# A change to a kernel

A Trainium2 kernel in raw Bass. Each change is traced through the code before it is run; then its result is given, and at the end why.

## The inputs

From the reference program:

~~~python
kernel_name = 'mk_perceiver_d1_seqx_r4_9c2898'
~~~

The reference program's inputs, by name, type and shape:

~~~text
x: float32 [16, 64, 1024]
ctx_4096: float32 [16, 1024, 1024]
L0_xattn_x1_scale: float32 [1]
L0_xattn_x1_zp: float32 [1]
L0_xattn_x2_scale: float32 [1]
L0_xattn_x2_zp: float32 [1]
L0_attn_Wqkv: float32 [1024, 1088]
L0_attn_Wo: float32 [1024, 1024]
L0_ffn_weight: float32 [1024, 1024]
L0_ffn_bias: float32 [1024]
L0_ffn_gate_w: float32 [8, 1024]
L0_ffn_in_channel_scale: float32 [8, 1024]
L0_ffn_out_channel_scale: float32 [8, 1024]
~~~

## The kernel

This version passes the check below. Parts that the changes do not touch are left out, as marked.

~~~python
from contextlib import ExitStack
import numpy as np
import concourse.bass as bass
from concourse import mybir
F32 = mybir.dt.float32
F16 = mybir.dt.float16
BF16 = mybir.dt.bfloat16
U8 = mybir.dt.uint8
FP8 = mybir.dt.float8e4
I16 = mybir.dt.int16
I32 = mybir.dt.int32
ALU = mybir.AluOpType
ACT = mybir.ActivationFunctionType
AX = mybir.AxisListType
P = 128
B, S, H = 16, 64, 1024
TILES = B * S // P
NH, D = 32, 32
NQKV = NH * D + 2 * D
KT = H // P
E = 8
HALF = 512
EPS = 1e-5
NEG_INF = -1e30
SCALE = float(D) ** -0.5
C_W, C_LN, C_ATT, C_XS = 256.0, 1024.0, 16.0, 16.0
ITEMS = 8
BLOCK = 32
RING = 4
BRING = 6
XBUFS = 4
BASE = 1024.0
BASE_PAIR = float(np.array([0x64006400], np.uint32).view(np.float32)[0])
def bias_factors():
    base = 2.0 ** (-2.0 ** (-(np.log2(NH) - 3)))
    slopes = (base ** np.arange(1, NH + 1, dtype=np.float64)).astype(np.float32)
    slopes = slopes.reshape(2, 2, 2, 2, 2).transpose(2, 0, 3, 1, 4).reshape(2, NH // 2)
    pos = np.arange(S, dtype=np.float32)
    d = pos[None, :] - pos[:, None]
    mask = np.where(d <= 0, np.float32(0), np.float32(NEG_INF)).astype(np.float32)
    return np.concatenate([np.repeat(slopes, S, axis=0), np.tile(d, (2, 1)), np.tile(mask, (2, 1))], axis=1)
class Step:
    def __init__(self, i):
        self.i = i
        self.next = i + 1 < TILES
    def is_step(self, *steps):
        return self.i in steps
    def use(self, name):
        return TURNS[name, self.i - (name not in ("T10", "T11", "Tk")) + 2 * (name == "T0")]
    def bank(self, name):
        return self.use(name) % 2
    def turn(self, name):
        return self.use(name) // 2
def turns():
    def of(t, names):
        return [(n, t) for n in names.split()]
# ... lines 57 to 69 left out
TURNS = turns()
class Chain:
    def __init__(self, e, sem):
        self.e, self.sem, self.n = e, sem, 0
    def link(self, ins):
        ins.then_inc(self.sem, 1)
        self.n += 1
        self.e.wait_ge(self.sem, self.n)
def run_steps(entry, step_0, step_1, opening, burst, closing):
    entry()
    step_0(Step(0))
    step_1(Step(1), Step(2))
    burst(Step(2))
    for i in range(3, TILES - 1):
        opening(Step(i))
        burst(Step(i))
    closing(Step(TILES - 1), Step(TILES), Step(TILES + 1))
def at_least(e, sem, value):
    if value > 0:
        e.wait_ge(sem, value)
def build(nc, x, context, wqkv, wo, w_t, bias, quant_in, small_in, scales_in, out):
    ctx = ExitStack()
    with ctx:
        def sb(name, shape, dt):
            return ctx.enter_context(nc.sbuf_tensor(name, shape, dt))
        def sem(name):
            return ctx.enter_context(nc.semaphore(name))
# ... lines 97 to 99 left out
        sgn = sb("sgn", [P, KT, H], FP8)
# ... lines 101 to 127 left out
        X = [sb(f"X{k}", [P, H], F32) for k in range(XBUFS)]
        XL = sb("XL", [P, H], F32)
# ... lines 130 to 133 left out
        XS = [sb(f"XS_{p}", [P, KT, P], F16) for p in ("hi", "lo")]
        ln2T = sb("ln2T", [P, KT, P], F32)
# ... lines 136 to 141 left out
        PT = [sb(f"PT_{p}", [P, 2, HALF], F16) for p in ("hi", "lo")]
        tok = sb("tok", [P, H], F32)
# ... lines 144 to 154 left out
        C = ctx.enter_context(nc.psum_tensor("C", [P, 2, HALF], F32))
        T = ctx.enter_context(nc.psum_tensor("T", [P, 2, HALF], F32))
        R = ctx.enter_context(nc.psum_tensor("R", [P, 4, HALF], F32))
# ... lines 158 to 208 left out
        s_xl2 = sem("s_xl2")
        s_x2b = sem("s_x2b")
        s_T2 = sem("s_T2")
        s_rl = sem("s_rl")
# ... lines 213 to 217 left out
        s_xs = sem("s_xs")
        s_xshi = sem("s_xshi")
        s_os = sem("s_os")
        s_ose = sem("s_ose")
        s_ffn = sem("s_ffn")
        s_fe = sem("s_fe")
        s_y = sem("s_y")
        s_xslo = sem("s_xslo")
        s_end = sem("s_end")
        s_free = [sem(f"s_free{k}") for k in range(2)]
        s_dve = sem("s_dve")
# ... lines 229 to 236 left out
        def uses(t, c):
            return t * 2 + c // RING + (2 if t > 1 else 0)
        def weight_uses(kind):
            return uses(1, ITEMS - 1) + {"wo": 1, "ffn": 2}[kind]
        def weight_piece(k):
            return ring[:, k, :].rearrange("p (k n) -> p k n", k=2)
        def piece(t, h, b):
            return t * 4 + 2 * h + b
        def heads(h, b):
            return Pr[:, b, h * HALF:(h + 1) * HALF]
        def by_head(h, b):
            return heads(h, b).rearrange("p (g k) -> p g k", k=S)
        def of_heads(h, b):
            return mx[:, b, 8 * h:8 * h + 8]
        def to_heads(h, b):
            return of_heads(h, b).unsqueeze(2).broadcast_to([P, 8, S])
        def scores_to(t, h):
            return R[:, 2:4, :] if t in (0, 1, TILES - 1) and h == 1 else R[:, 0:2, :]
        def subtract_max(e, t, h, b):
            e.wait_ge(s_mx, piece(t, h, b) + 1)
            e.tensor_tensor(by_head(h, b), by_head(h, b), to_heads(h, b), ALU.subtract)\
                .then_inc(s_sub[b], 1)
        def attT_half(part, h):
            return attT[part][:, 4 * h:4 * h + 4, :].rearrange("p g (b t) -> p b g t", b=2)
        scales_raw = [X[2 + k][0:4 * E, :] for k in range(2)]
        def project_to(m, n):
            if m == TILES - 2:
                return C[:, n, :]
            return C[:, 1 - n, :] if m == 0 else R[:, n, :]
        def query_to(i, n):
            return C[:, 1 - n, :] if i == 1 else R[:, 2 + n, :]
        def ffn_to(t, n):
            return C[:, n, :] if t == TILES - 2 else R[:, 2 + n, :]
        def outscale_to(t):
            return R[:, 2:4, :] if t == TILES - 2 else R[:, 0:2, :]
        last_sums = (R[:, 2, :], C[:, 0, 0:HALF // 2], C[:, 1, 0:HALF // 2])
        last_cols = (slice(0, HALF), slice(HALF, 3 * HALF // 2), slice(3 * HALF // 2, H))
        last_rows = (slice(0, 2), slice(2, 4), slice(4, KT))
        def last_scales(c):
            return R[:, 3, :] if c == 2 else T[:, Step(TILES).bank(f"is{c}"), 0:HALF // 2]
        block = ctx.enter_context(nc.Block())
        @block.sync
        def _(e):
            def load_piece(slot, use, dst, src):
                at_least(e, s_rf[slot], use)
                e.dma_start(dst, src).then_inc(s_ld[slot], 16)
            def load_context(t, first, count):
                for c in range(first, first + count):
                    pair, b = divmod(c, 2)
                    src = ctx_v[t * 2 + b:t * 2 + b + 1, :, 2 * pair:2 * pair + 2, :]
                    load_piece(c % RING, uses(t, c),
                               ring[:, c % RING, :].rearrange("p (k n) -> p k n", k=2),
                               src.rearrange("o p k n -> (o p) k n"))
            def turn_over(t):
                e.wait_ge(s_a, t + 1)
                at_least(e, s_ctx, t * 4)
                e.dma_start_transpose(out=aT[:, :, :], in_=a16[:, :]).then_inc(s_aT, 16)
            e.dma_start(quant[:, :], quant_in).then_inc(s_quant, 16)
            def loads(t):
                load_context(t, 0, 4)
                if t == 0:
                    e.dma_start(X[1][:, :], x_v[1]).then_inc(s_x[1], 16)
                load_context(t, 4, 2)
                if t == 3:
                    turn_over(t)
                if t == 0:
                    for k in range(2):
                        e.dma_start(scales_raw[k], scales_in[:, k, :]).then_inc(s_scales, 16)
                load_context(t, 6, 2)
                if t > 3:
                    turn_over(t)
            loads(0)
            for k in range(KT):
                e.dma_start(wqkv_raw[k], wqkv_v[:, k, :]).then_inc(s_lw[k], 16)
            loads(1)
            e.wait_ge(s_prep, 3)
            e.dma_start(X[2][:, :], x_v[2]).then_inc(s_x[0], 16)
            for k in range(KT // 2):
                load_piece(k, weight_uses("wo"), weight_piece(k), wo_v[:, 2 * k:2 * k + 2, :])
            for k in range(KT // 2):
                load_piece(k, weight_uses("ffn"), weight_piece(k), wt_v[:, 2 * k:2 * k + 2, :])
            load_context(2, 0, 4)
            e.dma_start(bias_sb[:, :], bias.rearrange("(o n) -> o n", o=1).broadcast_to([P, H]))\
                .then_inc(s_bias, 16)
            load_context(2, 4, 2)
            turn_over(2)
            load_context(2, 6, 2)
            for t in range(3, TILES):
                loads(t)
            def store(t, cols):
                e.dma_start(out_v[t, :, cols], X[t % XBUFS][:, cols]).then_inc(s_out, 16)
            e.wait_ge(s_y, (TILES - 1) * 2)
            store(TILES - 2, slice(0, H))
            for n in range(2):
                e.wait_ge(s_y, (TILES - 1) * 2 + n + 1)
                store(TILES - 1, last_cols[n])
            e.wait_ge(s_end, 1)
            store(TILES - 1, last_cols[2])
            e.wait_ge(s_out, 16 * (TILES + 2))
        dq = 1.0 / (C_W * C_LN)
        @block.gpsimd
        def _(e):
# ... lines 339 to 352 left out
            def inv_std(k, t):
                e.wait_ge(s_st[k], t + 1)
                link(e.tensor_tensor(rstd[k][:, 0:1], mv[k][:, 1:2], consts[:, 1:2], ALU.add))
                e.tensor_tensor(rstd[k][:, 1:2], rstd[k][:, 0:1], consts[:, 0:1], ALU.pow)\
                    .then_inc(s_rstd[k], 1)
            def with_row_sum(t):
                e.wait_ge(s_row, t + 1)
                x_t = X[t % XBUFS]
                e.tensor_tensor(x_t[:, :], x_t[:, :], rowsum[:, 1:2].broadcast_to([P, H]), ALU.add)\
                    .then_inc(s_xc, 1)
            def with_bias(m):
                if m == 0:
                    e.wait_ge(s_bias, 16)
                e.wait_ge(s_xl2, m + 1 + (m == TILES - 1))
                x_m = X[m % XBUFS]
                e.tensor_tensor(x_m[:, :], x_m[:, :], bias_sb[:, :], ALU.add).then_inc(s_x2b, 1)
            def total(t, n):
                cols, x_t = slice(n * HALF, (n + 1) * HALF), X[t % XBUFS]
                e.wait_ge(s_fe, t * 2 + n + 1)
                if n == 0:
                    e.wait_ge(s_x2b, t + 1)
                e.tensor_tensor(x_t[:, cols], x_t[:, cols], XL[:, cols], ALU.add).then_inc(s_y, 1)
            def normalize(t, h, b):
                e.wait_ge(s_rcp, piece(t, h, b) + 1)
                e.tensor_tensor(by_head(h, b), by_head(h, b), to_heads(h, b), ALU.mult).then_inc(s_nrm, 1)
            def entry():
                inv_std(0, 0)
                with_row_sum(0)
                inv_std(0, 1)
                with_row_sum(1)
            def step_0(s):
                inv_std(1, 0)
                subtract_max(e, 0, 0, 0)
                subtract_max(e, 0, 0, 1)
# ... lines 387 to 422 left out
            def burst(s):
                if not s.is_step(2):
                    inv_std(2, s.i - 1)
                if s.next:
                    with_row_sum(s.i + 1)
                subtract_max(e, s.i, 0, 1)
                normalize(s.i, 0, 0)
                normalize(s.i, 0, 1)
            def closing(s, last, end):
# ... lines 432 to 434 left out
                inv_std(1, t)
                normalize(m, 1, 1)
                with_bias(m - 1)
                total(m - 1, 0)
                total(m - 1, 1)
                subtract_max(e, t, 0, 1)
                normalize(t, 0, 0)
                normalize(t, 0, 1)
                subtract_max(e, t, 1, 1)
                normalize(t, 1, 0)
                normalize(t, 1, 1)
                inv_std(2, m)
                with_bias(m)
                inv_std(2, t)
                with_bias(t)
                total(m, 0)
                total(m, 1)
                x_t = X[t % XBUFS]
                for n in range(2):
                    cols = last_cols[n]
                    e.wait_ge(s_fe, t * 2 + n + 1)
                    e.tensor_tensor(x_t[:, cols], x_t[:, cols], XL[:, cols], ALU.add).then_inc(s_y, 1)
            run_steps(entry, step_0, step_1, opening, burst, closing)
        @block.scalar
        def _(e):
            def hi_part(dst, src, scale, done):
                e.activation(dst, src, ACT.Identity, scale=scale).then_inc(done, 1)
            def load_x(t):
                if t < XBUFS:
                    e.wait_ge(s_prep, 3)
                else:
                    e.wait_ge(s_out, 16 * (t - XBUFS + 1))
                e.dma_start(X[t % XBUFS][:, :], x_v[t]).then_inc(s_x[t % 2], 16)
            def conv(t, c):
                slot, use = c % RING, uses(t, c)
                e.wait_ge(s_ld[slot], (use + 1) * 16)
                before = (t - 1) * 4 + 4 if c < 2 else (t - 1) * 4 + c // 2 + 1
                at_least(e, s_ctx, before if c < BRING else t * 4 + 1)
                e.activation(b8[:, c % BRING, :], ring[:, slot, :], ACT.Identity, scale=qR2,
                             bias=qZ2).then_inc(s_rf[slot], 1)
            def wqkv_hi(first, count):
                for k in range(first, first + count):
                    e.wait_ge(s_lw[k], 16)
                    e.activation(Wqkv[0][:, k, :], wqkv_raw[k], ACT.Identity, scale=C_W).then_inc(s_whi, 1)
            def wo_hi(k):
                e.wait_ge(s_ld[k], (weight_uses("wo") + 1) * 16)
                if k == 0:
                    e.wait_ge(s_wlo, KT)
                e.activation(Wo[0][:, 2 * k:2 * k + 2, :], weight_piece(k), ACT.Identity, scale=C_W)\
                    .then_inc(s_whi, 1)
            def sign(k):
                e.wait_ge(s_ld[k], (weight_uses("ffn") + 1) * 16)
                e.activation(sgn[:, 2 * k:2 * k + 2, :], weight_piece(k), ACT.Sign, scale=1.0,
                             saturate=False).then_inc(s_rf[k], 1)
            def exp(t, h, b):
                e.wait_ge(s_sub[b], t * 2 + h + 1)
                e.activation(heads(h, b), heads(h, b), ACT.Exp).then_inc(s_exp, 1)
            def outscale_copy(s):
                t = s.i - 2
                e.wait_ge(s_os, t + 1)
                e.wait_ge(s_T2, t * 2 + 2)
                if t == TILES - 1:
                    e.wait_ge(s_y, t * 2)
                e.activation(XL[:, :], outscale_to(t).rearrange("p a n -> p (a n)"), ACT.Identity)\
                    .then_inc(s_ose, 1)
            def store(s):
                t = s.i - 2
                e.wait_ge(s_y, t * 2 + 2)
                e.dma_start(out_v[t:t + 1].rearrange("o p h -> (o p) h"), X[t % XBUFS][:, :])\
                    .then_inc(s_out, 16)
            def pt_hi(s, h, b):
                n = piece(s.i - 1, h, b)
                e.wait_ge(s_PT, n + 1)
                at_least(e, s_pv, n - 1)
                hi_part(PT[0][:, b, :], T[:, s.bank(f"PT{h}{b}"), :], 1.0, s_pthi)
            def o_hi(s, h):
                m = s.i - 1
                e.wait_ge(s_pv, m * 4 + 2 * h + 2)
                if h == 0:
                    at_least(e, s_wolow, m)
                else:
                    at_least(e, s_wo, m * 2)
                e.activation(attT_half(0, h), T[:, s.bank(f"O{h}"), :]
                             .rearrange("p (b g t) -> p b g t", b=2, t=S),
                             ACT.Identity, scale=C_ATT).then_inc(s_ohi, 1)
            def t1_hi(s, c):
                e.wait_ge(s_T1, s.i * 2 + c + 1)
                if c == 0:
                    at_least(e, s_qT, s.i * 2)
                hi_part(T16[0][:, 4 * c:4 * c + 4, :].rearrange("p k t -> p (k t)"),
                        T[:, s.bank(f"T1{c}"), :], C_LN, s_t1hi)
            def k_copy(s):
                e.wait_ge(s_kv, s.i + 1)
                at_least(e, s_Tk, s.i)
                e.activation(k_sb[:, :].rearrange("p (r d) -> p r d", r=4),
                             C[:, 0, 0:D].unsqueeze(1).broadcast_to([P, 4, D]), ACT.Identity,
                             scale=dq).then_inc(s_k, 1)
            def v_copy(s):
                e.wait_ge(s_kv, s.i + 1)
                at_least(e, s_pv, (s.i - 1) * 4)
                hi, _ = vbd[s.i % 2]
                for b in range(2):
                    for h in range(2):
                        last = e.activation(hi[h * S:(h + 1) * S, b, h * D:(h + 1) * D],
                                            C[b * S:(b + 1) * S, 0, D:2 * D], ACT.Identity, scale=dq)
                last.then_inc(s_vhi, 1)
            def t2_copy(s, c):
                m = s.i - 1
                e.wait_ge(s_T2, m * 2 + c + 1)
                hi_part(ln2T[:, 4 * c:4 * c + 4, :].rearrange("p k t -> p (k t)"),
                        T[:, s.bank(f"T2{c}"), :], 1.0, s_free[s.bank(f"T2{c}")])
            def q_hi(s, c):
                e.wait_ge(s_qT, s.i * 2 + c + 1)
                at_least(e, s_sc, s.i * 2)
                hi_part(qT[0][:, :, 4 * c:4 * c + 4, :].rearrange("p b g t -> p b (g t)"),
                        query_to(s.i, c).rearrange("p (b q) -> p b q", b=2), dq, s_qhi)
            def k_hi(s):
                e.wait_ge(s_Tk, s.i + 1)
                if s.is_step(0):
                    e.wait_ge(s_const, 16)
                at_least(e, s_sc, s.i * 2)
                for j in range(2):
                    last = e.activation(kbd[0][:, :, j * S:(j + 1) * S],
                                        T[:, s.bank("Tk"), 0:P].rearrange("p (b k) -> p b k", b=2),
                                        ACT.Identity, scale=pair_sb[:, j:j + 1])
                last.then_inc(s_khi, 1)
            def t0_copy(s):
                bank = s.bank("T0")
                e.wait_ge(s_T0, s.i + 2)
                at_least(e, s_ctx, s.i * 4 + 4)
                e.activation(aT[:, :, :].rearrange("p k t -> p (k t)"), T[:, bank, :].bitcast(F16),
                             ACT.Identity).then_inc(s_free[bank], 1)
            def router_exp(s):
                m = s.i - 1
                e.wait_ge(s_nmx, m + 1)
                e.activation(rt[:, E:2 * E], rl[:, 0:E], ACT.Exp, bias=rs[:, 0:1]).then_inc(s_rexp, 1)
            def rt_copy(s):
                m = s.i - 1
                e.wait_ge(s_rT, m + 1)
                at_least(e, s_os, m)
                hi_part(rT[:, :], T[0:4 * E, s.bank("rT"), :].bitcast(F16)[:, 0:P], 1.0,
                        s_free[s.bank("rT")])
            def xs_hi(s, c):
                m = s.i - 1
                e.wait_ge(s_xs, m * 2 + c + 1)
                if c == 0:
                    at_least(e, s_ffn, m * 2)
                hi_part(XS[0][:, 4 * c:4 * c + 4, :], ln2T[:, 4 * c:4 * c + 4, :], 1.0, s_xshi)
# ... lines 583 to 588 left out
            def entry():
                conv(0, 0)
                conv(0, 1)
                conv(0, 2)
                t0_copy(Step(-1))
                conv(0, 3)
                conv(0, 4)
                conv(0, 5)
# ... lines 597 to 721 left out
            def closing(s, last, end):
# ... lines 723 to 741 left out
                exp(t, 0, 1)
                q_hi(s, 1)
                exp(t, 1, 0)
                pt_hi(last, 0, 0)
                pt_hi(last, 0, 1)
                exp(t, 1, 1)
                o_hi(last, 0)
                pt_hi(last, 1, 0)
                pt_hi(last, 1, 1)
                t2_copy(s, 0)
                t2_copy(s, 1)
                o_hi(last, 1)
                router_exp(s)
                rt_copy(s)
                xs_hi(s, 0)
                xs_hi(s, 1)
                outscale_copy(last)
                t2_copy(last, 0)
                t2_copy(last, 1)
                router_exp(last)
                rt_copy(last)
                e.wait_ge(s_ffn, t * 2)
                for c, rows in enumerate(last_rows):
                    e.wait_ge(s_xs, t * 2 + c + 1)
                    hi_part(XS[0][:, rows, :], ln2T[:, rows, :], 1.0, s_xshi)
                outscale_copy(end)
            run_steps(entry, step_0, step_1, opening, burst, closing)
        @block.vector
        def _(e):
            chain = Chain(e, s_dve)
            link = chain.link
            def lo_part(dst, src, hi, scale, done):
                if scale == 1.0:
                    e.tensor_tensor(dst, src, hi, ALU.subtract).then_inc(done, 1)
                else:
                    e.scalar_tensor_tensor(dst, src, scale, hi, ALU.mult, ALU.subtract)\
                        .then_inc(done, 1)
            e.memset(bfill[:, 0:BRING * H // 2], BASE_PAIR).then_inc(s_fill, 1)
            e.wait_ge(s_quant, 16)
            link(e.reciprocal(qR2, qS2))
            link(e.tensor_scalar(qZ2s, qZ2, BASE, None, ALU.add))
            e.tensor_tensor(qS12, qS1, qS2, ALU.mult).then_inc(s_prep, 1)
            e.wait_ge(s_prep, 1)
            link(e.reciprocal(qR1, qS1))
            link(e.tensor_scalar(zi32[:, :], qZ1, 0.0, 255.0, ALU.max, ALU.min))
            link(e.tensor_copy(qZi, zi32[:, :]))
# ... lines 788 to 797 left out
            def wqkv_lo(first, count):
                for k in range(first, first + count):
                    e.wait_ge(s_whi, k + 1)
                    lo_part(Wqkv[1][:, k, :], wqkv_raw[k], Wqkv[0][:, k, :], C_W, s_wlo)
            def wo_lo(k):
                e.wait_ge(s_whi, KT + k + 1)
                hi, lo = (w[:, 2 * k:2 * k + 2, :] for w in Wo)
                lo_part(lo, weight_piece(k), hi, C_W, s_rf[k])
            def attention_bias():
                e.wait_ge(s_const, 16)
                table = alibi_sb[:, :].rearrange("p (g k) -> p g k", k=S)
                heads_by_keys = [P, NH // 2, S]
                link(e.tensor_tensor(table, slopes_sb.unsqueeze(2).broadcast_to(heads_by_keys),
                                     dist_sb.unsqueeze(1).broadcast_to(heads_by_keys), ALU.mult))
                e.tensor_tensor(table, table, mask_sb.unsqueeze(1).broadcast_to(heads_by_keys), ALU.add)\
                    .then_inc(s_alibi, 1)
            def scales_by_part(k):
                if k == 0:
                    e.wait_ge(s_const, 16)
                    e.wait_ge(s_scales, 32)
                part, raw = scales[:, k, :], scales_raw[k]
                link(e.tensor_copy(part, raw))
                link(e.tensor_scalar(part, part, sign_sb, None, ALU.mult))
                last = e.scalar_tensor_tensor(part, raw, lower_sb, part, ALU.mult, ALU.add)
                if k == 0:
                    link(last)
                else:
                    last.then_inc(s_prep, 1)
            def conv(t, c):
                e.wait_ge(s_ld[c % RING], (uses(t, c) + 1) * 16)
                e.wait_ge(s_ctx, t * 4 + 1 if c >= BRING else (t - 1) * 4 + c // 2 + 1)
                e.tensor_scalar(b8[:, c % BRING, :], ring[:, c % RING, :], qR2, qZ2, ALU.mult, ALU.add)\
                    .then_inc(s_rf[c % RING], 1)
            def half_stats(k, src, h):
                link(e.bn_stats(st[k][:, h, :], src[:, h * HALF:(h + 1) * HALF]))
            def stats(k, src, halves=(0, 1)):
                for h in halves:
                    half_stats(k, src, h)
                e.sem_inc(s_step, 1)
                e.bn_aggr(mv[k][:, :], st[k][:, :, :].rearrange("p a s -> p (a s)")).then_inc(s_st[k], 1)
            def norm(k, t, dst, src, ins_done):
                e.wait_ge(s_rstd[k], t + 1)
                ins = e.tensor_scalar(dst[:, :], src[:, :], mv[k][:, 0:1], rstd[k][:, 1:2],
                                      ALU.subtract, ALU.mult)
                ins_done(ins)
            def norm0_rows(t):
                at_least(e, s_T1, 2 * t if t > 1 else 0)
                e.wait_ge(s_rstd[0], t + 1)
                link(e.tensor_scalar(tok[:, :], x_in(t)[:, :], mv[0][:, 0:1], rstd[0][:, 1:2],
                                     ALU.subtract, ALU.mult))
                at_least(e, s_T0, min(t, 2))
                at_least(e, s_aT, 16 * (t - 2))
                link(e.tensor_scalar(aq, tok[:, :], qR1, qZ1, ALU.mult, ALU.add))
            def norm0_quant(t):
                link(e.tensor_scalar(aq, aq, 0.0, 255.0, ALU.max, ALU.min))
                at_least(e, s_xc, t)
                e.tensor_scalar(a16[:, :], aq, qZi, None, ALU.subtract, ALU.add,
                                accum_out=rowsum[:, 0:1]).then_inc(s_a, 1)
                e.wait_ge(s_a, t + 1)
                e.tensor_scalar(rowsum[:, 1:2], rowsum[:, 0:1], qKf, qC, ALU.add, ALU.mult)\
                    .then_inc(s_row, 1)
            def x_in(t):
                return X[t % XBUFS]
            def stats0(t):
                e.wait_ge(s_x[t % 2], 16 * (t // 2 + 1))
                stats(0, x_in(t))
            def x1(s):
                src = X[s.i % XBUFS]
                e.wait_ge(s_ctx, s.i * 4 + 4)
                e.wait_ge(s_xc, s.i + 1)
                e.scalar_tensor_tensor(src[:, :], C[:, :, :].rearrange("p a n -> p (a n)"), qS12,
                                       src[:, :], ALU.mult, ALU.add).then_inc(s_x1, 1)
                e.wait_ge(s_x1, s.i + 1)
                stats(1, src)
            def norm1(s):
                at_least(e, s_T1, s.i * 2)
                norm(1, s.i, tok, X[s.i % XBUFS], lambda ins: ins.then_inc(s_xl1, 1))
            def t1_lo(s, c):
                bank = s.bank(f"T1{c}")
                e.wait_ge(s_t1hi, s.i * 2 + c + 1)
                sl = slice(4 * c, 4 * c + 4)
                lo_part(T16[1][:, sl, :].rearrange("p k t -> p (k t)"), T[:, bank, :],
                        T16[0][:, sl, :].rearrange("p k t -> p (k t)"), C_LN, s_free[bank])
# ... lines 881 to 890 left out
            def q_lo(s, c):
                e.wait_ge(s_qhi, s.i * 2 + c + 1)
                hi, lo = (t[:, :, 4 * c:4 * c + 4, :].rearrange("p b g t -> p b (g t)") for t in qT)
                lo_part(lo, query_to(s.i, c).rearrange("p (b q) -> p b q", b=2), hi, dq, s_qlo)
# ... lines 895 to 904 left out
            def scores_in(t, h, b):
                e.wait_ge(s_sc, t * 2 + h + 1)
                if piece(t, h, b) == 0:
                    e.wait_ge(s_alibi, 1)
                at_least(e, s_PT, piece(t - 1, h, b) + 1)
                rows, bias_rows = (r.rearrange("p (r c) -> p r c", r=2)
                                   for r in (heads(h, b), alibi_sb[:, h * HALF:(h + 1) * HALF]))
                e.scalar_tensor_tensor(rows, scores_to(t, h)[:, :, b * 256:(b + 1) * 256], SCALE, bias_rows,
                                       ALU.mult, ALU.add).then_inc(s_stt, 1)
            def row_max(t, h, b):
                e.wait_ge(s_stt, piece(t, h, b) + 1)
                e.tensor_reduce(of_heads(h, b), by_head(h, b), AX.X, ALU.max).then_inc(s_mx, 1)
            def row_sum(t, h, b):
                e.wait_ge(s_exp, piece(t, h, b) + 1)
                link(e.tensor_reduce(of_heads(h, b), by_head(h, b), AX.X, ALU.add))
                e.reciprocal(of_heads(h, b), of_heads(h, b)).then_inc(s_rcp, 1)
            def pt_lo(s, h, b):
                bank = s.bank(f"PT{h}{b}")
                e.wait_ge(s_pthi, piece(s.i - 1, h, b) + 1)
                lo_part(PT[1][:, b, :], T[:, bank, :], PT[0][:, b, :], 1.0, s_free[bank])
            def o_lo(s, h):
                bank = s.bank(f"O{h}")
                e.wait_ge(s_ohi, (s.i - 1) * 2 + h + 1)
                for b in range(2):
                    last = e.scalar_tensor_tensor(
                        attT_half(1, h)[:, b, :, :],
                        T[:, bank, b * 256:(b + 1) * 256].rearrange("p (g t) -> p g t", t=S),
                        C_ATT, attT_half(0, h)[:, b, :, :], ALU.mult, ALU.subtract)
                last.then_inc(s_free[bank], 1)
            def x2(s, n):
                m = s.i - 1
                x_m = X[m % XBUFS]
                e.wait_ge(s_wo, m * 2 + n + 1)
                cols = slice(n * HALF, (n + 1) * HALF)
                e.scalar_tensor_tensor(x_m[:, cols], project_to(m, n), 1.0 / (C_W * C_ATT), x_m[:, cols],
                                       ALU.mult, ALU.add).then_inc(s_x2, 1)
                e.wait_ge(s_x2, m * 2 + n + 1)
                if n == 0:
                    half_stats(2, x_m, 0)
                else:
                    stats(2, x_m, (1,))
            def last_norm2(m):
                e.wait_ge(s_T1, TILES * 2)
                e.wait_ge(s_rstd[2], m + 1)
                for n in range(2):
                    cols = slice(n * HALF, (n + 1) * HALF)
                    e.tensor_scalar(tok[:, cols], X[m % XBUFS][:, cols], mv[2][:, 0:1],
                                    rstd[2][:, 1:2], ALU.subtract, ALU.mult).then_inc(s_xl2, 1)
            def norm2(s):
                m = s.i - 1
                at_least(e, s_y, (s.i - 1) * 2)
                norm(2, m, XL, X[m % XBUFS], lambda ins: ins.then_inc(s_xl2, 1))
            def router_max(s):
                m, bank = s.i - 1, s.bank("rl")
                e.wait_ge(s_rl, m + 1)
                e.transpose(rl[:, :], T[:, bank, 0:BLOCK]).then_inc(s_free[bank], 1)
                e.wait_ge(s_free[bank], s.turn("rl") + 1)
                e.tensor_reduce(rs[:, 0:1], rl[:, 0:E], AX.X, ALU.max, negate=True).then_inc(s_nmx, 1)
            def router_probs(s):
                m = s.i - 1
                e.wait_ge(s_rexp, m + 1)
                link(e.tensor_reduce(rs[:, 1:2], rt[:, E:2 * E], AX.X, ALU.add))
                link(e.reciprocal(rs[:, 2:3], rs[:, 1:2]))
                link(e.tensor_scalar(rt[:, 2 * E:3 * E], rt[:, E:2 * E], rs[:, 2:3], None, ALU.mult))
                at_least(e, s_rT, m)
                r2 = rt[:, 2 * E:3 * E].unsqueeze(1).broadcast_to([P, 2, E])
                link(e.tensor_copy(rstack[:, 0:2, :], r2))
                e.tensor_tensor(rstack[:, 2:4, :], r2, rstack[:, 0:2, :], ALU.subtract)\
                    .then_inc(s_rst, 1)
            def xs(s, c):
                m, bank, sl = s.i - 1, s.bank(f"is{c}"), slice(4 * c, 4 * c + 4)
                e.wait_ge(s_is, m * 2 + c + 1)
                rows = ln2T[:, sl, :].rearrange("p k t -> p (k t)")
                e.scalar_tensor_tensor(rows, T[:, bank, :], C_XS, rows, ALU.mult, ALU.mult)\
                    .then_inc(s_xs, 1)
            def xs_lo(s, c):
                m, bank, sl = s.i - 1, s.bank(f"is{c}"), slice(4 * c, 4 * c + 4)
                e.wait_ge(s_xshi, m * 2 + c + 1)
                lo_part(XS[1][:, sl, :], ln2T[:, sl, :], XS[0][:, sl, :], 1.0, s_free[bank])
            def result(s, n):
                t = s.i - 2
                cols = slice(n * HALF, (n + 1) * HALF)
                e.wait_ge(s_ose, t + 1)
                e.wait_ge(s_ffn, t * 2 + n + 1)
                e.scalar_tensor_tensor(XL[:, cols], ffn_to(t, n), 1.0 / C_XS, XL[:, cols],
                                       ALU.mult, ALU.mult).then_inc(s_fe, 1)
            def last_xs(c):
                e.wait_ge(s_is, (TILES - 1) * 2 + c + 1)
                rows = ln2T[:, last_rows[c], :].rearrange("p k t -> p (k t)")
                e.scalar_tensor_tensor(rows, last_scales(c), C_XS, rows, ALU.mult, ALU.mult)                    .then_inc(s_xs, 1)
            def last_xs_lo(c):
                e.wait_ge(s_xshi, (TILES - 1) * 2 + c + 1)
                rows = last_rows[c]
                lo_part(XS[1][:, rows, :], ln2T[:, rows, :], XS[0][:, rows, :], 1.0, s_xslo)
            def last_result(n):
                cols = last_cols[n]
                e.wait_ge(s_ose, TILES)
                e.wait_ge(s_ffn, (TILES - 1) * 2 + n + 1)
                e.scalar_tensor_tensor(XL[:, cols], last_sums[n], 1.0 / C_XS, XL[:, cols],
                                       ALU.mult, ALU.mult).then_inc(s_fe, 1)
            def softmax_in(t, h):
                scores_in(t, h, 0)
                scores_in(t, h, 1)
                row_max(t, h, 0)
                if t > 1:
                    subtract_max(e, t, h, 0)
                row_max(t, h, 1)
            def entry():
                stats0(0)
                norm0_rows(0)
                norm0_quant(0)
                attention_bias()
                stats0(1)
                norm0_rows(1)
                norm0_quant(1)
                scales_by_part(0)
                conv(0, 7)
                scales_by_part(1)
            def step_0(s):
                x1(s)
# ... lines 1025 to 1097 left out
            def opening(s):
# ... lines 1099 to 1113 left out
                t1_lo(s, 1)
                result(s, 1)
                x2(s, 0)
                x2(s, 1)
# ... lines 1118 to 1140 left out
            def closing(s, last, end):
# ... lines 1142 to 1148 left out
                row_sum(m, 1, 1)
                result(s, 0)
                t1_lo(s, 0)
                t1_lo(s, 1)
                pt_lo(s, 1, 0)
                pt_lo(s, 1, 1)
                result(s, 1)
                v_lo(s)
                k_lo(s)
# ... lines 1158 to 1170 left out
                pt_lo(last, 0, 1)
                row_sum(t, 1, 1)
                x2(s, 0)
                o_lo(last, 0)
                x2(s, 1)
                pt_lo(last, 1, 0)
                norm2(s)
                pt_lo(last, 1, 1)
                o_lo(last, 1)
                router_max(s)
                router_probs(s)
                x2(last, 0)
                xs(s, 0)
                xs(s, 1)
                xs_lo(s, 0)
                xs_lo(s, 1)
                x2(last, 1)
                last_norm2(t)
                result(last, 0)
                router_max(last)
                router_probs(last)
                result(last, 1)
                last_xs(0)
                last_xs(1)
                last_xs_lo(0)
                last_xs(2)
                last_xs_lo(1)
                last_xs_lo(2)
                for n in range(3):
                    last_result(n)
                x_t, cols = X[t % XBUFS], last_cols[2]
                e.wait_ge(s_fe, t * 2 + 3)
                e.wait_ge(s_x2b, TILES)
                e.tensor_tensor(x_t[:, cols], x_t[:, cols], XL[:, cols], ALU.add).then_inc(s_end, 1)
            run_steps(entry, step_0, step_1, opening, burst, closing)
        @block.tensor
        def _(e):
            e.wait_ge(s_init, 1)
            e.wait_ge(s_prep, 2)
            uneven = e.alloc_register("uneven")
            e.reg_load(uneven, zflag[0:1, 0:1])
            low, high = range(KT // 2), range(KT // 2, KT)
            def k_low(ks):
                return ks[0] == 0
            def bank_for(s, name):
                bank = s.bank(name)
                at_least(e, s_free[bank], s.turn(name))
                return bank
            def emptied(s, name):
                e.wait_ge(s_free[s.bank(name)], s.turn(name) + 1)
            def split_product(dst, lhs, rhs, first, last):
                e.matmul(dst, lhs[0], rhs[0], start=first, stop=False)
                e.matmul(dst, lhs[0], rhs[1], start=False, stop=False)
                return e.matmul(dst, lhs[1], rhs[0], start=False, stop=last)
            def keep_clock(count, bank=3):
                for _ in range(count):
                    e.matmul(R[:, bank, :], ident_h[:, :], Wqkv[0][:, 0, 0:HALF], start=True, stop=True)
            def t0(s):
                bank = bank_for(s, "T0")
                e.wait_ge(s_a, s.i + 2)
                for k in range(KT):
                    at = slice(k * P, (k + 1) * P)
                    last = e.transpose(T[:, bank, :].bitcast(F16)[:, at], a16[:, at], ident_h[:, :])
                last.then_inc(s_T0, 1)
            def context(t, pair):
                if pair == 0:
                    if t < 2:
                        emptied(Step(t - 1), "T0")
                    else:
                        e.wait_ge(s_aT, 16 * (t - 1))
                    if t == 2:
# ... lines 1242 to 1248 left out
                def products(k, lhs, first, last):
                    for n in range(2):
                        for b in range(2):
                            ins = e.matmul(C[b * S:(b + 1) * S, n, :], lhs(b),
                                           b16[:, (2 * pair + b) % BRING, k, n * HALF:(n + 1) * HALF],
                                           start=first, stop=last)
                    return ins
                def rows(k):
                    return lambda b: aT[:, 2 * pair + k, b * S:(b + 1) * S]
                products(0, rows(0), pair == 0, False)
                with e.If_ne(uneven, 0):
                    for k in range(2):
                        for part in range(3):
                            products(k, lambda b: zfrac[:, part, :], False, False)
                products(1, rows(1), False, pair == 3).then_inc(s_ctx, 1)
            def transposes(s, name, blocks, done):
                bank = bank_for(s, name)
                for n, src in enumerate(blocks):
                    last = e.transpose(T[:, bank, n * P:(n + 1) * P], src, ident[:, :])
                last.then_inc(done, 1)
            def t1(s):
                e.wait_ge(s_xl1, s.i + 1)
                for c in range(2):
                    transposes(s, f"T1{c}", [tok[:, k * P:(k + 1) * P] for k in range(4 * c, 4 * c + 4)], s_T1)
            def kv(s, ks=range(KT)):
                if k_low(ks):
# ... lines 1275 to 1304 left out
            def tk(s):
                e.wait_ge(s_k, s.i + 1)
                transposes(s, "Tk", [k_sb[:, :]], s_Tk)
# ... lines 1308 to 1328 left out
            def pt(s, h, b):
                e.wait_ge(s_nrm, piece(s.i - 1, h, b) + 1)
                transposes(s, f"PT{h}{b}", [heads(h, b)[:, n * P:(n + 1) * P] for n in range(4)], s_PT)
# ... lines 1332 to 1369 left out
            def t2(s):
                m = s.i - 1
                rows = tok if m == TILES - 1 else XL
                e.wait_ge(s_xl2, m + 1)
                for c in range(2):
                    if c == 1 and m == TILES - 1:
                        e.wait_ge(s_xl2, m + 2)
                    transposes(s, f"T2{c}", [rows[:, k * P:(k + 1) * P] for k in range(4 * c, 4 * c + 4)],
                               s_T2)
            def router(s):
                bank = bank_for(s, "rl")
                emptied(s, "T20")
                for k in range(KT):
                    if k == KT // 2:
                        emptied(s, "T21")
                    for j in range(P // BLOCK):
                        at = slice(j * BLOCK, (j + 1) * BLOCK)
                        last = e.matmul(T[j * BLOCK:j * BLOCK + E, bank, 0:BLOCK], gate_sb[:, k, :], ln2T[:, k, at],
                                        start=k == 0, stop=k == KT - 1)
                last.then_inc(s_rl, 1)
            def router_t(s):
                bank = bank_for(s, "rT")
                e.wait_ge(s_rst, s.i)
                e.transpose(T[0:4 * E, bank, :].bitcast(F16)[:, 0:P],
                            rstack[:, :, :].rearrange("p a e -> p (a e)"), ident_h[:, :])\
                    .then_inc(s_rT, 1)
# ... lines 1396 to 1406 left out
            def outscale(s, n):
                if s.i < TILES:
                    emptied(Step(s.i - 1), f"is{n}")
                if s.is_step(2):
                    e.wait_ge(s_x2, 3 + n)
                elif s.i <= TILES:
                    e.wait_ge(s_stt, piece(s.i - 1, 1, 1) + 1)
                elif n == 0:
                    e.wait_ge(s_x2, TILES * 2)
                ins = e.matmul(outscale_to(s.i - 2)[:, n, :], rT[:, :], outsc[:, n * HALF:(n + 1) * HALF],
                               start=True, stop=True)
                if n == 1:
                    ins.then_inc(s_os, 1)
            def ffn(s, n, ks):
                if s.is_step(2) and n == 0 and k_low(ks):
                    e.wait_ge(s_stt, piece(1, 1, 1) + 1)
                if n == 0 and s.i <= TILES:
                    emptied(Step(s.i - 1), "is0" if ks[0] < KT // 2 else "is1")
                if s.i == TILES and n == 0:
                    e.wait_ge(s_x2, 2 * (TILES - 1))
                for k in ks:
                    for part in range(2):
                        last = e.matmul(ffn_to(s.i - 2, n), XS[part][:, k, :],
                                        sgn[:, k, n * HALF:(n + 1) * HALF],
                                        start=k == 0 and part == 0, stop=k == KT - 1 and part == 1)
                if k == KT - 1:
                    last.then_inc(s_ffn, 1)
            def last_inscale(s, c):
                if c < 2:
                    bank_for(s, f"is{c}")
                if c == 0:
                    emptied(s, "rT")
                rows = last_rows[c]
                for k in range(rows.start, rows.stop):
                    at = (k - rows.start) * P
                    last = e.matmul(last_scales(c)[:, at:at + P], insc[:, k * P:(k + 1) * P],
                                    rT[:, :], start=True, stop=True)
                last.then_inc(s_is, 1)
            def last_ffn(n, chunks):
                cols = last_cols[n]
                if n > 0 and chunks[0] == 0:
                    e.wait_ge(s_fe, (TILES - 2) * 2 + n)
                for c in chunks:
                    e.wait_ge(s_xslo, c + 1)
                    for k in range(last_rows[c].start, last_rows[c].stop):
                        for part in range(2):
                            last = e.matmul(last_sums[n], XS[part][:, k, :], sgn[:, k, cols],
                                            start=k == 0 and part == 0, stop=k == KT - 1 and part == 1)
                if k == KT - 1:
                    last.then_inc(s_ffn, 1)
            def entry():
                t0(Step(-1))
                context(0, 0)
                context(0, 1)
            def step_0(s):
                context(0, 2)
                t0(s)
                context(0, 3)
                e.wait_ge(s_whi, 1)
                keep_clock(9)
                t1(s)
                keep_clock(4)
                for k in range(KT):
                    kv(s, [k])
                    query(s, 0, [k])
                    if k < KT - 2:
                        query(s, 1, [k])
                tk(s)
# ... lines 1475 to 1479 left out
            def step_1(s, ahead):
                context(1, 2)
                e.wait_ge(s_stt, piece(0, 0, 1) + 1)
                keep_clock(10, bank=1)
                context(1, 3)
                pt(s, 0, 0)
                pt(s, 0, 1)
                keep_clock(12)
                t1(s)
                keep_clock(5)
                kv(s)
                query(s, 0, low[:2])
# ... lines 1492 to 1528 left out
                context(2, 3)
                ffn(ahead, 0, low)
                ffn(ahead, 0, high)
                outscale(ahead, 0)
                outscale(ahead, 1)
                ffn(ahead, 1, low)
                t1(ahead)
                ffn(ahead, 1, high)
            def opening(s):
# ... lines 1538 to 1551 left out
                pv(s, 1)
                ffn(s, 1, high)
                t1(s)
                project(s, 0, high)
# ... lines 1556 to 1576 left out
            def closing(s, last, end):
                context(s.i, 2)
                ffn(s, 0, low)
                pt(s, 0, 0)
                pt(s, 0, 1)
                context(s.i, 3)
                ffn(s, 0, high)
                outscale(s, 0)
                outscale(s, 1)
                pv(s, 0)
                ffn(s, 1, low)
                ffn(s, 1, high[:2])
                t1(s)
                ffn(s, 1, high[2:])
                pt(s, 1, 0)
                pt(s, 1, 1)
# ... lines 1593 to 1608 left out
                pv(last, 0)
                project(s, 1, high)
                pt(last, 1, 0)
                pt(last, 1, 1)
                project(last, 0, low)
                t2(s)
                project(last, 1, low[:2])
                pv(last, 1)
                project(last, 1, low[2:])
                router(s)
                project(last, 0, high)
                router_t(s)
                project(last, 1, high[:1])
                inscale(s, 0)
                inscale(s, 1)
                outscale(last, 0)
                outscale(last, 1)
                project(last, 1, high[1:])
                ffn(last, 0, low)
                ffn(last, 0, high)
                t2(last)
                ffn(last, 1, low)
                router(last)
                ffn(last, 1, high)
                router_t(last)
                keep_clock(2)
                for c in range(3):
                    last_inscale(last, c)
                outscale(end, 0)
                outscale(end, 1)
                keep_clock(3, bank=2)
                for n in range(3):
                    last_ffn(n, [0])
                for n in range(3):
                    last_ffn(n, [1, 2])
            run_steps(entry, step_0, step_1, opening, burst, closing)
_INS = ["x", "ctx_4096", "L0_attn_Wqkv", "L0_attn_Wo", "L0_ffn_weight", "L0_ffn_bias"]
_SCALARS = ["L0_xattn_x1_scale", "L0_xattn_x1_zp", "L0_xattn_x2_scale", "L0_xattn_x2_zp"]
def small_table(gate_w):
    t = np.zeros((P, 4), np.float32)
    rows = np.arange(P)
    lower = rows[:4 * E] // E % 2
    t[:4 * E, 0] = 1 - 2 * lower
    t[:4 * E, 1] = lower
    t[:, 2] = rows // D % 2 == 0
    t[:, 3] = rows // D % 2 == 1
    gate = gate_w.T.reshape(KT, P, E).transpose(1, 0, 2).reshape(P, KT * E)
    return np.concatenate([t, gate, bias_factors()], axis=1).astype(np.float32)
def kernel(**inputs):
    import concourse.bacc as bacc
    from concourse.bass_utils import run_bass_kernel_spmd
    arrays = {n: np.asarray(inputs[n]) for n in _INS}
    arrays["L0_ffn_weight"] = arrays["L0_ffn_weight"].T
    quant = np.concatenate([np.asarray(inputs[n]).reshape(1) for n in _SCALARS])
    arrays["quant_in"] = np.tile(quant[None, :], (P, 1))
    arrays["small_in"] = small_table(np.asarray(inputs["L0_ffn_gate_w"]))
    scales = [np.asarray(inputs[n]) for n in ("L0_ffn_in_channel_scale", "L0_ffn_out_channel_scale")]
    arrays["scales_in"] = np.tile(np.stack(scales, axis=1), (4, 1, 1))
    arrays = {n: np.ascontiguousarray(a) for n, a in arrays.items()}
    nc = bacc.Bacc("TRN2", target_bir_lowering=False, num_devices=1)
    args = [nc.dram_tensor(n, a.shape, mybir.dt.from_np(a.dtype), kind="ExternalInput").ap()
            for n, a in arrays.items()]
    out = nc.dram_tensor("out", (B, S, H), F32, kind="ExternalOutput").ap()
# ... lines 1672 to 1675 left out
~~~

## The check

Each version is built for the chip and then run in the instruction-level simulator with its race detector on. The run must end, and the outputs must be finite and agree with the reference within bounds. A version can fail by a data race, a semaphore race, a deadlock, NaN or inf, wrong values, a read of memory that it has not written, or a refusal by the build. The simulator fills memory that was never written with NaN and refuses most reads of bytes that still belong to an earlier tile.

## Change 1, to the kernel above

~~~diff
--- before.py
+++ after.py
@@ -269,9 +269,12 @@
             return C[:, n, :] if t == TILES - 2 else R[:, 2 + n, :]
         def outscale_to(t):
             return R[:, 2:4, :] if t == TILES - 2 else R[:, 0:2, :]
+        def of_out_scales(t):
+            return tok if t == TILES - 1 else XL
         last_sums = (R[:, 2, :], C[:, 0, 0:HALF // 2], C[:, 1, 0:HALF // 2])
         last_cols = (slice(0, HALF), slice(HALF, 3 * HALF // 2), slice(3 * HALF // 2, H))
         last_rows = (slice(0, 2), slice(2, 4), slice(4, KT))
+        last_xs_parts = [p[:, :, :].rearrange("p b n -> p (b n)").rearrange("p (k t) -> p k t", k=KT) for p in PT]
         def last_scales(c):
             return R[:, 3, :] if c == 2 else T[:, Step(TILES).bank(f"is{c}"), 0:HALF // 2]
         block = ctx.enter_context(nc.Block())
@@ -453,7 +456,7 @@
                 for n in range(2):
                     cols = last_cols[n]
                     e.wait_ge(s_fe, t * 2 + n + 1)
-                    e.tensor_tensor(x_t[:, cols], x_t[:, cols], XL[:, cols], ALU.add).then_inc(s_y, 1)
+                    e.tensor_tensor(x_t[:, cols], x_t[:, cols], tok[:, cols], ALU.add).then_inc(s_y, 1)
             run_steps(entry, step_0, step_1, opening, burst, closing)
         @block.scalar
         def _(e):
@@ -493,9 +496,7 @@
                 t = s.i - 2
                 e.wait_ge(s_os, t + 1)
                 e.wait_ge(s_T2, t * 2 + 2)
-                if t == TILES - 1:
-                    e.wait_ge(s_y, t * 2)
-                e.activation(XL[:, :], outscale_to(t).rearrange("p a n -> p (a n)"), ACT.Identity)\
+                e.activation(of_out_scales(t)[:, :], outscale_to(t).rearrange("p a n -> p (a n)"), ACT.Identity)\
                     .then_inc(s_ose, 1)
             def store(s):
                 t = s.i - 2
@@ -760,10 +761,9 @@
                 t2_copy(last, 1)
                 router_exp(last)
                 rt_copy(last)
-                e.wait_ge(s_ffn, t * 2)
                 for c, rows in enumerate(last_rows):
                     e.wait_ge(s_xs, t * 2 + c + 1)
-                    hi_part(XS[0][:, rows, :], ln2T[:, rows, :], 1.0, s_xshi)
+                    hi_part(last_xs_parts[0][:, rows, :], ln2T[:, rows, :], 1.0, s_xshi)
                 outscale_copy(end)
             run_steps(entry, step_0, step_1, opening, burst, closing)
         @block.vector
@@ -995,12 +995,12 @@
             def last_xs_lo(c):
                 e.wait_ge(s_xshi, (TILES - 1) * 2 + c + 1)
                 rows = last_rows[c]
-                lo_part(XS[1][:, rows, :], ln2T[:, rows, :], XS[0][:, rows, :], 1.0, s_xslo)
+                lo_part(last_xs_parts[1][:, rows, :], ln2T[:, rows, :], last_xs_parts[0][:, rows, :], 1.0, s_xslo)
             def last_result(n):
                 cols = last_cols[n]
                 e.wait_ge(s_ose, TILES)
                 e.wait_ge(s_ffn, (TILES - 1) * 2 + n + 1)
-                e.scalar_tensor_tensor(XL[:, cols], last_sums[n], 1.0 / C_XS, XL[:, cols],
+                e.scalar_tensor_tensor(tok[:, cols], last_sums[n], 1.0 / C_XS, tok[:, cols],
                                        ALU.mult, ALU.mult).then_inc(s_fe, 1)
             def softmax_in(t, h):
                 scores_in(t, h, 0)
@@ -1189,19 +1189,19 @@
                 result(last, 0)
                 router_max(last)
                 router_probs(last)
-                result(last, 1)
                 last_xs(0)
                 last_xs(1)
                 last_xs_lo(0)
                 last_xs(2)
                 last_xs_lo(1)
                 last_xs_lo(2)
+                result(last, 1)
                 for n in range(3):
                     last_result(n)
                 x_t, cols = X[t % XBUFS], last_cols[2]
                 e.wait_ge(s_fe, t * 2 + 3)
                 e.wait_ge(s_x2b, TILES)
-                e.tensor_tensor(x_t[:, cols], x_t[:, cols], XL[:, cols], ALU.add).then_inc(s_end, 1)
+                e.tensor_tensor(x_t[:, cols], x_t[:, cols], tok[:, cols], ALU.add).then_inc(s_end, 1)
             run_steps(entry, step_0, step_1, opening, burst, closing)
         @block.tensor
         def _(e):
@@ -1450,7 +1450,7 @@
                     e.wait_ge(s_xslo, c + 1)
                     for k in range(last_rows[c].start, last_rows[c].stop):
                         for part in range(2):
-                            last = e.matmul(last_sums[n], XS[part][:, k, :], sgn[:, k, cols],
+                            last = e.matmul(last_sums[n], last_xs_parts[part][:, k, :], sgn[:, k, cols],
                                             start=k == 0 and part == 0, stop=k == KT - 1 and part == 1)
                 if k == KT - 1:
                     last.then_inc(s_ffn, 1)
@@ -1627,20 +1627,19 @@
                 ffn(last, 0, low)
                 ffn(last, 0, high)
                 t2(last)
-                ffn(last, 1, low)
+                ffn(last, 1, low[:3])
                 router(last)
-                ffn(last, 1, high)
+                ffn(last, 1, low[3:])
+                ffn(last, 1, high[:3])
                 router_t(last)
-                keep_clock(2)
+                ffn(last, 1, high[3:])
                 for c in range(3):
                     last_inscale(last, c)
                 outscale(end, 0)
                 outscale(end, 1)
-                keep_clock(3, bank=2)
+                keep_clock(2, bank=2)
                 for n in range(3):
-                    last_ffn(n, [0])
-                for n in range(3):
-                    last_ffn(n, [1, 2])
+                    last_ffn(n, [0, 1, 2])
             run_steps(entry, step_0, step_1, opening, burst, closing)
 _INS = ["x", "ctx_4096", "L0_attn_Wqkv", "L0_attn_Wo", "L0_ffn_weight", "L0_ffn_bias"]
 _SCALARS = ["L0_xattn_x1_scale", "L0_xattn_x1_zp", "L0_xattn_x2_scale", "L0_xattn_x2_zp"]
~~~

### Trace

1. Hunks in order.
- `of_out_scales(t)` picks `tok` for t = 7 (`TILES` = 16·64/128 = 8), otherwise `XL`. `last_xs_parts` views the two `PT` tensors as `[P, KT, P]`.
- Gpsimd's last two adds read `tok`.
- `outscale_copy` writes `of_out_scales(t)` and loses `wait_ge(s_y, 14)`.
- Scalar's closing loses `wait_ge(s_ffn, 14)`, and its last high parts go to `PT[0]`.
- Vector: the last low parts go to `PT[1]`, `last_result` works in `tok`, `result(last, 1)` moves behind `last_xs_lo(2)`, and the final add reads `tok`.
- Tensor: `last_ffn` reads the `PT` views, `ffn(last, 1, ...)` is cut into four pieces, `keep_clock(2)` goes, `keep_clock(3, bank=2)` becomes 2, and `last_ffn` runs all chunks per n.

2. Shape and legality of the view. `PT` is `[P, 2, 512]` F16, so 1024 elements per partition, equal to 8·128. Merging `(b n)` is contiguous and splitting by `k=KT` gives rows of 128. `XS` is also F16 with `[P, KT, P]`, so the matmul's stationary slice `[:, k, :]` keeps its dtype and its 128 columns. `tok` is `[P, H]` F32 in SBUF, like `XL`, and gpsimd may read it. No tensor is added, so space does not change.

3. Who still reads `PT` when scalar writes `PT[0]`? The readers are `pv(last, h)` on tensor and `pt_lo(last, h, b)` on vector. Scalar ran `o_hi(last, 1)` earlier, with `e.wait_ge(s_pv, m * 4 + 2 * h + 2)` = 28+2+2 = 32, the last pv count for tile 7. The body of `pv` is left out. There is a second route in printed lines: scalar waits `s_xs` >= 15, raised by `last_xs(0)`, which waits `s_is` >= 15. That comes from `last_inscale(last, 0)`, behind `pv(last, 1)` on tensor, and the Trainium skill's TensorE page says matmuls complete in program order. The vector reads in `pt_lo(last, 1, 1)` precede `last_xs(0)` on vector's strict FIFO queue. Between them vector runs `router_probs(last)`, a chain of completed instructions. Both readers are finished.

4. `PT[1]`: vector writes it in `last_xs_lo(c)` after `s_xshi` >= 15+c. The old readers are the same pv matmuls, already closed by vector's own wait on `s_is`. The old writer is vector itself.

5. Do the new readers see whole data? `last_rows` covers 0–1, 2–3 and 4–7, all eight rows. `last_ffn` for chunk c waits `s_xslo` >= c+1. That increment follows the vector read of `last_xs_parts[0]`, which followed scalar's `s_xshi`. So the high part is ordered transitively and the low part directly. Every row is written under the `PT` views before the matmul reads it.

6. What did `wait_ge(s_ffn, 14)` on scalar protect? It held the overwrite of `XS[0]` until `ffn(last, 1)` had read it. The new writes do not touch `XS`, so that hazard is gone. Scalar's read of `ln2T` is covered by `s_xs` >= 15+c. Vector's `last_xs(c+1)` meanwhile writes other rows. `router(last)` read `ln2T` before `last_inscale` on tensor, hence before `s_is` 15.

7. What did `wait_ge(s_y, 14)` protect? It covered the copy into `XL` against `total(6, n)` on gpsimd. The copy now targets `tok`. Old readers of `tok` are the transposes in `t2(last)`. Scalar keeps `e.wait_ge(s_T2, t * 2 + 2)` = 16, which both T2 groups of tile 7 must reach. `last_norm2` wrote `tok` before raising `s_xl2`, on which t2 waited, so the write-after-write is ordered too.

8. Readers of the new `tok`: `last_result(n)` waits `s_ose` >= 8, the copy of t = 7, then rewrites `last_cols[n]`. Gpsimd reads columns 0–511 at `s_fe` >= 15 and 512–767 at 16. Vector's final add takes 768–1023 at `s_fe` >= 17. The column ranges are disjoint, and each `s_fe` increment comes from vector in order. For t = 6, `outscale_copy(last)` and `result(last, n)` still both use `XL`, and `total(6, n)` reads `XL`, so the names agree.

9. Could moving `result(last, 1)` close a cycle? It waits `s_ose` >= 7 and `s_ffn` >= 14. `s_ffn` 14 now comes from `ffn(last, 1, high[3:])`, k = 7, so `if k == KT - 1` fires. The earlier pieces end at k = 2, 3 and 6 and raise nothing. That piece needs only `router_t(last)` ahead of it, fed by `router_probs(last)`, which vector runs before `last_xs(0)`.
Then `last_ffn(0, [0,1,2])` needs `s_xslo` 1, 2, 3, all ahead of the moved call on vector. `last_ffn(1)` waits `s_fe` >= 13, raised by `result(last, 0)`. `last_ffn(2)` waits `s_fe` >= 14, raised by the moved call, which needs no last_ffn. No loop exists.

10. Semaphore counts after the move: `s_fe` is still 13, 14, 15, 16, 17 from vector in that order. `s_ffn` may stand at 15 or 16 when vector tests >= 14; only tensor raises it, in order, so the wait still means the same 14 increments. `s_y` is still raised by gpsimd alone, 13 through 16, and sync's waits fit.

11. PSUM banks. `ffn_to(6, 1)` is `C[:, 1, :]`. Between its pieces stand `router` and `router_t`, which write T, so clearing written-bits there leaves the C bank 1 sum alone. `start` is true only at k = 0, part 0.
`result(last, 0)` reads C bank 0 while tensor writes C bank 1. The moved `result(last, 1)` reads C bank 1 while tensor is in T, R or C bank 0; the first new write of C bank 1 is `last_ffn(2)`, behind `s_fe` >= 14. `last_ffn(1)` on C bank 0 is behind 13.

12. R banks without `keep_clock(2)`. Is R bank 3 free when `last_inscale(last, 2)` writes it? `outscale_copy(last)` read R 2:4 ahead of `t2_copy(last, 0)` on scalar, and `router(last)` waits for that copy through `emptied(s, "T20")`; `router_t(last)` again waits on scalar's later `router_exp`. Closed. `keep_clock(2, bank=2)` writes R bank 2, whose reader is that same finished copy, and `last_ffn(0)` restarts it with `start`. `outscale(end, 0)` waits `s_x2` >= 16 before R bank 0, so `x2(last, n)` is done. Scalar then reads R banks 0 and 1 while tensor works in R 2 and C.

13. The last sums, n by n: R bank 2, C bank 0, C bank 1. `last_result(0)` reads R bank 2 at `s_ffn` >= 15, when tensor has moved to C bank 0. `last_result(1)` reads C bank 0 at 16, while tensor is in C bank 1. No bank is shared, and each group runs k = 0..7 with one start and one stop, so the values match the former split.

14. Weighing. The riskiest new access is scalar's write of `PT[0]` without the `s_ffn` wait; it is closed by `e.wait_ge(s_xs, t * 2 + c + 1)` through `s_is` behind `pv(last, 1)`. The `tok` overwrite is closed by `e.wait_ge(s_T2, t * 2 + 2)`. Left-out lines (`turns`, parts of closing, the body of pv) carry no part of the change. The forecast is that the version passes.

Verdict before the run: it passes the check (chance of passing: 90 in 100).

### Result

The version failed with a data race.

~~~text
RaceCondition: Single-core race (core 0)
READ(X3) without proper synchronization with prior op WRITE(X3) which is Pool instruction #145, but this READ is only synchronized with Pool instructions through #144.
Prior Instruction I-525 :  PL TensorTensor wait:S[s_xl2]>=9 out=[dt.float32@X3_set:[[1024, 128], [1, 1024]]] in=[dt.float32@X3_set:[[1024, 128], [1, 1024]], dt.float32@bias_sb_set:[[1024, 128], [1, 1024]]] op=AluOpType.add  update:S[s_x2b]++1
Current Instruction I-532 :  PL TensorTensor wait:S[s_fe]>=15 out=[dt.float32@X3_set:[[1024, 128], [1, 512]]] in=[dt.float32@X3_set:[[1024, 128], [1, 512]], dt.float32@tok_set:[[1024, 128], [1, 512]]] op=AluOpType.add  update:S[s_y]++1
~~~

## Trying a fix

Both instructions named are on Pool. I-525 is `with_bias(t)` for tile 7: it waits `s_xl2` >= 9, writes all of X3 and raises `s_x2b` to 8. I-532 is the closing add for n = 0: it waits only `s_fe` >= 15 and reads X3 columns 0–511. Before the change, `outscale_copy(end)` waited `s_y` >= 14, raised by `total(6, 1)`, behind #145 on Pool; `s_ose` 8 and `s_fe` 15 carried that order back. Removing the wait cut this route, which step 7 took as guarding `XL` only. `total(m, 0)` asks for `s_x2b` >= 7, one short. Pool needs its own wait for `s_x2b` >= `TILES` before the loop; restoring the `s_y` wait would tie the `tok` copy to tile 6 again. One wait serves both adds, and vector's final add already has it.

~~~diff
--- before.py
+++ after.py
@@ -454,4 +454,5 @@
                 total(m, 1)
                 x_t = X[t % XBUFS]
+                e.wait_ge(s_x2b, TILES)
                 for n in range(2):
                     cols = last_cols[n]
~~~

`with_bias` runs once per tile, so `s_x2b` ends at 8 and the wait covers exactly the write of I-525, for both adds. That instruction is already issued and needs only `s_xl2` 9 from `last_norm2(t)`, so no cycle arises, and no count changes. The remaining risk is another ordering that the removed `s_y` or `s_ffn` wait supplied; the printed uses of `tok`, `XL` and the `PT` views each have their own route. Chance of passing: 90 in 100.

The patched version passed the check.

The run confirms the missing Pool order and shows no second fault; the patched version was not run on a chip. The wait cures the race and gives up none of change 1: before it, the adds also came after `with_bias(t)`, by way of `s_y`. That `with_bias` runs once per tile rests partly on left-out lines, though vector's own wait for `TILES` fits. Inside the loop, ahead of the first add, the same wait would also do.

## Why change 1 failed

The rule comes from the message: the checker wants a semaphore path or an explicit drain even between these two instructions of one engine, here Pool. Before change 1 that path was a detour, from Pool through scalar and vector back to Pool. The new wait is a true ordering, not silencing.

Both operands start at partition 0, so each Q7 core rereads only what it wrote. The Trainium skill's GPSIMD page says a core starts the next instruction once it finishes its share, and puts the stale-read hazard on a different core's partitions. Probably only the checker objects; a chip is not run.

The trace in hindsight. Step 7 assumed that a wait guards just the buffer named beside it, without following what else travelled along it: Pool's own progress past `with_bias(t)`.

Step 8 then checked the last adds for `tok` alone and skipped their other operand, `x_t`. The printed code showed the gap: after the change, the latest Pool instruction that `last_result` is ordered behind is the one that raises `s_rstd[2]` last, and it comes just before `with_bias(t)`. Vector's final add, with its explicit `e.wait_ge(s_x2b, TILES)`, was a visible contrast.

Step 14 consequently named the wrong riskiest access: the `PT[0]` write was ordered, and the read of `x_t` was not.

To carry over. When a change deletes a cross-engine wait, list every later access that got its order through it, including an engine's read of its own earlier write, and find a remaining semaphore path or an explicit drain for each operand, not only for the buffer that was moved.
